# A change to a kernel

A Trainium2 kernel in raw Bass. Each change is traced through the code before it is run; then its result is given, and at the end why.

## The kernel

This version passes the check below. Parts that the changes do not touch are left out, as marked.

~~~python
from contextlib import ExitStack
import concourse.bass as bass
from concourse import mybir
ALU = mybir.AluOpType
ACT = mybir.ActivationFunctionType
F32 = mybir.dt.float32
F16 = mybir.dt.float16
I32 = mybir.dt.int32
AX_X = mybir.AxisListType.X
P = 128
LN_EPS = 1e-5
BN_EPS = 1e-5
SUM_SCALE = 2.0 ** 60
X_SCALE = 2.0 ** 4
W0_SCALE = 2.0 ** 8
ADJ_SCALE = 2.0 ** 10
X1_SCALE = 2.0 ** 8
SPAN = 16
B_LAG = 10
C_LAG = 14
class Slot:
    def __init__(self, p, r, total, span=SPAN):
        self.p, self.r, self.total, self.span = p, r, total, span
        self.fixed = isinstance(p, int)
    def live(self, lag=0):
        return not self.fixed or 0 <= self.span * self.p + self.r - lag < self.total
    def mod(self, m, lag=0):
        return (self.r - lag) % m
    def div(self, m, lag=0):
        return self.p * (self.span // m) + (self.r - lag) // m
    def count(self, per=1, plus=0, lag=0):
        return self.p * (self.span * per) + (per * (self.r - lag) + plus)
def wait(eng, sem, value):
    if isinstance(value, int) and value <= 0:
        return
    eng.wait_ge(sem, value)
def held(eng, value):
    return value if isinstance(value, int) else eng.to_reg(value)
def gnn_program(nc, x, adj, mean_rel, prec_rel, w0, router_w, router_b, expert_w, gamma, beta, x1_spill,
                out_spill, out):
    NB, NR, D = x.shape
    NK = mean_rel.shape[0]
    E = expert_w.shape[0]
    T = NR // P
    C = D // P
    G = 4
    HALF = NR // 2
    TILES = NB * T
    KW = D // NK
    assert T == 8 and C == 4 and NK == 4 and HALF == 512 and KW == P and TILES % SPAN == 0
    with ExitStack() as ctx:
        def sb(name, shape, dt=F32):
            return ctx.enter_context(nc.sbuf_tensor(name, shape, dt))
        def sem(name):
            return ctx.enter_context(nc.semaphore(name))
        def sems(name, n):
            return [sem(f"{name}{i}") for i in range(n)]
        adj_in = sb("adj_in", [P, 2, NR])
        x_in = sb("x_in", [P, T, D])
# ... lines 60 to 66 left out
        zT = sb("zT", [P, 2, C, HALF])
        o_stage = sb("o_stage", [P, 2, HALF])
# ... lines 69 to 77 left out
        y_stat = sb("y_stat", [P, 2, 6])
# ... lines 79 to 108 left out
        b_scale = sb("b_scale", [P, NB, C])
        b_bias = sb("b_bias", [P, NB, C])
        ps_adjT = ctx.enter_context(nc.psum_tensor("ps_adjT", [P, 2, 512], F32))
        ps_xT = ctx.enter_context(nc.psum_tensor("ps_xT", [P, 512], F32))
        ps_h = ctx.enter_context(nc.psum_tensor("ps_h", [P, 512], F32))
        ps_z = ctx.enter_context(nc.psum_tensor("ps_z", [P, 2, 512], F32))
        ps_o = ctx.enter_context(nc.psum_tensor("ps_o", [P, 512], F32))
        ps_s = ctx.enter_context(nc.psum_tensor("ps_s", [P, 512], F32))
# ... lines 117 to 119 left out
        o_stored = sems("o_stored", 2)
        x1_stored = sems("x1_stored", 2)
# ... lines 122 to 124 left out
        pe_adjT, pe_xT, pe_h, pe_z, pe_o = (sem(f"pe_{k}") for k in ("adjT", "xT", "h", "z", "o"))
        pe_mean, pe_score, pe_w0, pe_hot, pe_back = (sem(f"pe_{k}") for k in ("mean", "score", "w0", "hot", "back"))
        act_sq, act_w, act_adjT, act_xT = (sem(f"act_{k}") for k in ("sq", "w", "adjT", "xT"))
        act_ln, act_rec, act_z, act_o = (sem(f"act_{k}") for k in ("ln", "rec", "z", "o"))
        act_lnv, act_rstd, act_bn, act_relu = (sem(f"act_{k}") for k in ("lnv", "rstd", "bn", "relu"))
        act_lnv2, act_rstd2, act_out = (sem(f"act_{k}") for k in ("lnv2", "rstd2", "out"))
        dve_tot, dve_ws, dve_y, dve_stat, dve_mv = (sem(f"dve_{k}") for k in ("tot", "ws", "y", "stat", "mv"))
        dve_x1, dve_ostat, dve_omv, dve_meanT = (sem(f"dve_{k}") for k in ("x1", "ostat", "omv", "meanT"))
        dve_routing, dve_oagg = sem("dve_routing"), sem("dve_oagg")
        dve_route, dve_const, dve_w0, dve_bn = (sem(f"dve_{k}") for k in ("route", "const", "w0", "bn"))
        dve_y2, dve_stat2, dve_mv2 = (sem(f"dve_{k}") for k in ("y2", "stat2", "mv2"))
        pool_nmr = sem("pool_nmr")
        dve_xT, dve_adjT = sem("dve_xT"), sem("dve_adjT")
        pool_const, pool_hi, pool_x1 = sem("pool_const"), sem("pool_hi"), sem("pool_x1")
        o_back, x1_back, y_stored = sems("o_back", 4), sems("x1_back", 4), sems("y_stored", 4)
        wgt_flat = wgt[:].rearrange("p a k n -> p (a k n)")
        adjT_flat = adjT[:].rearrange("p a h t n -> p (a h t n)").bitcast(F32)
        x1p_flat = x1p[:].rearrange("p a h t n -> p (a h t n)").bitcast(F32)
        bn_a = tot[:, 0, 0:2 * NB * C * E]
        BUF = T * D
        areas = [wgt_flat[:, 0:BUF], x_in[:].rearrange("p t n -> p (t n)"),
                 adjT_flat[:, 0:BUF], adjT_flat[:, BUF:2 * BUF],
                 wgt_flat[:, BUF:2 * BUF], x1p_flat[:, 0:BUF],
                 adjT_flat[:, 2 * BUF:3 * BUF], adjT_flat[:, 3 * BUF:4 * BUF]]
        o_buf = [areas[2 * i].rearrange("p (c n) -> p c n", c=C) for i in range(4)]
        y_buf = [areas[2 * i + 1].rearrange("p (t n) -> p t n", t=T) for i in range(4)]
        ps_y = [ps_adjT[:, 0, :], ps_adjT[:, 1, :], ps_xT[:], ps_h[:]]
        PAIRS = TILES // SPAN
        LAST = TILES + C_LAG + 1
        def run_slots(eng, body):
            for r in range(SPAN):
                body(Slot(0, r, TILES))
            with eng.Fori(1, PAIRS) as p:
                for r in range(SPAN):
                    body(Slot(p, r, TILES))
            for n in range(TILES, LAST):
                body(Slot(PAIRS, n - TILES, TILES))
        def run_steps(eng, body, last):
            for i in range(4):
                body(Slot(0, i, NB, 4))
            with eng.Fori(1, NB // 4) as q:
                for i in range(4):
                    body(Slot(q, i, NB, 4))
            for i in range(last):
                body(Slot(NB // 4, i, NB, 4))
        def batch_of(s, lag=0):
            return NB - 1 if s.fixed and 4 * s.p + s.r == lag else s.count(1, plus=-1, lag=lag)
        def kept(unit):
            return unit.fixed and SPAN * unit.p + unit.r - (C_LAG + 1) >= TILES - T
        def out_unit(s):
            half, k = s.mod(T, C_LAG + 1) // 4, s.mod(4, C_LAG + 1)
            return o_buf[0][:, k, half * HALF:(half + 1) * HALF] if kept(s) else o_stage[:, k % 2, :]
        BN_VAR, BN_DONE = 10, 18
        block = ctx.enter_context(nc.Block())
        @block.sync
        def _(sp):
            sp.dma_start(neg_mu[:], mean_rel.rearrange("(o k) -> o k", o=1).broadcast_to([P, NK])).then_inc(const_landed, 16)
            sp.dma_start(neg_alpha[:], prec_rel.rearrange("(o k) -> o k", o=1).broadcast_to([P, NK])).then_inc(const_landed, 16)
            def load_adj(s, ahead):
                squared = held(sp, s.count(4, plus=4 * (ahead - 1)))
                transposed = held(sp, s.count(2, plus=2 * (ahead - 1)))
                wait(sp, act_sq, squared)
                wait(sp, pe_adjT, transposed)
                k = s.mod(2, -ahead)
                src = adj.rearrange("b (t p) n -> (b t) p n", p=P)[s.count(1, plus=ahead)]
                sp.dma_start(adj_in[:, k, :], src).then_inc(adj_landed[k], 16)
            def load_x(s, ahead):
                if s.mod(G, T - ahead) == 0 and s.live(T - ahead):
                    split = held(sp, s.count(1, plus=G, lag=T - ahead))
                    stored = held(sp, s.div(T, T - ahead) * 16 + 16)
                    wait(sp, pool_x1, split)
                    wait(sp, x1_stored[s.mod(T, T - ahead) // G], stored)
                k = s.mod(T, -ahead)
                src = x.rearrange("b (t p) n -> (b t) p n", p=P)[s.count(1, plus=ahead)]
                sp.dma_start(x_in[:, k, :], src).then_inc(x_landed[k], 16)
            for k in range(2):
                sp.dma_start(adj_in[:, k, :], adj[0, k * P:(k + 1) * P, :]).then_inc(adj_landed[k], 16)
                sp.dma_start(x_in[:, k, :], x[0, k * P:(k + 1) * P, :]).then_inc(x_landed[k], 16)
                if k == 0:
                    sp.dma_start(wgt[:, 1, :, 0:D], w0.rearrange("n o d -> o n d")).then_inc(w0_landed, 16)
            sp.dma_start(rw[:], router_w.rearrange("(c p) e -> p c e", p=P)).then_inc(const_landed, 16)
            sp.dma_start(rb[:], router_b.rearrange("(o e) -> o e", o=1)).then_inc(const_landed, 16)
            def body(s):
                fetch = s.mod(T, C_LAG) == 0 and s.live(C_LAG)
                if fetch:
                    routed = held(sp, s.div(T, C_LAG) + 1)
                    used = held(sp, s.count(1, lag=C_LAG))
                    wait(sp, dve_route, routed)
                    wait(sp, pe_o, used)
                if s.live(-2):
                    load_x(s, 2)
                if fetch:
                    m = s.mod(2 * T, C_LAG) // T
                    e = sp.value_load(sc_int[0:1, m:m + 1], min_val=0, max_val=E - 1)
                    sp.dma_start(w_sel[:], expert_w.rearrange("e (c p) k -> e p c k", p=P)[e]).then_inc(w_landed, 16)
                if s.live(-2):
                    load_adj(s, 2)
            for r in range(SPAN):
                body(Slot(0, r, TILES))
            with sp.Fori(1, PAIRS - 1) as p:
                for r in range(SPAN):
                    body(Slot(p, r, TILES))
            for n in range(TILES - SPAN, LAST):
                body(Slot(n // SPAN, n % SPAN, TILES))
            def last_pass(s):
                if s.live():
                    i, b = s.mod(4), batch_of(s)
                    first = s.fixed and s.p == 0
                    load = not (first and i == 0)
                    if load:
                        if first:
                            sp.wait_ge(pe_z, TILES if i == 3 else TILES - T)
                            if i == 2:
                                sp.wait_ge(dve_ws, NK * TILES)
                        else:
                            sp.wait_ge(pe_back, s.count(T, lag=3))
                            if i > 0:
                                sp.wait_ge(o_back[i], s.div(4) * 16)
                        for k in range(2):
                            sp.wait_ge(o_stored[k], s.count(64))
                            sp.wait_ge(x1_stored[k], s.count(16))
                        sp.dma_start(o_buf[i], out_spill.rearrange("b (c p) n -> b p c n", p=P)[b]).then_inc(o_back[i], 16)
                if s.live(4):
                    j = s.mod(4)
                    for g in range(2):
                        sp.wait_ge(act_out, s.count(T, plus=(g + 1) * G, lag=4))
                        dst = out.rearrange("b (g t p) n -> b g p t n", g=2, p=P)[batch_of(s, 4), g]
                        sp.dma_start(dst, y_buf[j][:, g * G:(g + 1) * G, :]).then_inc(y_stored[j], 16)
                if s.live() and load:
                    if not first:
                        sp.wait_ge(y_stored[i], s.div(4) * 32)
                        if i > 0:
                            sp.wait_ge(x1_back[i], s.div(4) * 16)
                    sp.dma_start(y_buf[i], x1_spill.rearrange("b (t p) n -> b p t n", p=P)[b]).then_inc(x1_back[i], 16)
            run_steps(sp, last_pass, 4)
            for i in range(4):
                sp.wait_ge(y_stored[i], NB // 4 * 32)
        @block.gpsimd
        def _(pool):
            nc.gpsimd.memset(ident[:], 0.0).then_inc(pool_const, 1)
            pool.wait_ge(pool_const, 1)
            nc.gpsimd.affine_select(out=ident[:], in_=ident[:], compare_op=ALU.not_equal, fill=1.0, base=0,
                                    pattern=[[-1, P]], channel_multiplier=1).then_inc(pool_const, 1)
            nc.gpsimd.iota(iota_i[:], pattern=[[1, E]], base=0, channel_multiplier=0).then_inc(pool_const, 1)
            with nc.allow_non_contiguous_dma("two small transposed tables"):
                for k in range(C):
                    pool.dma_start(gamT[:, :, k], gamma[:, k * P:(k + 1) * P].rearrange("e p -> p e")).then_inc(bn_landed, 16)
                    pool.dma_start(betT[:, :, k], beta[:, k * P:(k + 1) * P].rearrange("e p -> p e")).then_inc(bn_landed, 16)
            def body(s):
                if s.mod(G) == 1 and s.live(G + 1):
                    pool.wait_ge(dve_x1, s.count(1, lag=1))
                    g = s.mod(SPAN, G + 1) // G
                    h, m = g % 2, g // 2
                    if h == 0:
                        wait(pool, pe_z, s.count(1, plus=-T, lag=G + 1))
                    dst = x1_spill.rearrange("b (g t p) n -> (b g) p t n", g=2, p=P)[s.div(G, G + 1)]
                    pool.dma_start(dst, x_in[:, h * G:(h + 1) * G, :]).then_inc(x1_stored[h], 16)
                    for t in range(h * G, (h + 1) * G):
                        nc.gpsimd.tensor_scalar(x1p[:, m, 0, t, :], x_in[:, t, :], 1.0, 1.0, ALU.mult,
                                                ALU.mult).then_inc(pool_hi, 1)
                        pool.wait_ge(pool_hi, s.count(1, plus=t - h * G + 1, lag=G + 1))
                        nc.gpsimd.tensor_tensor(x1p[:, m, 1, t, :], x_in[:, t, :], x1p[:, m, 0, t, :],
                                                ALU.subtract).then_inc(pool_x1, 1)
                if s.live(C_LAG + 1) and not kept(s):
                    pool.wait_ge(act_o, s.count(1, plus=1, lag=C_LAG + 1))
                    k = s.mod(4, C_LAG + 1)
                    half = s.mod(T, C_LAG + 1) // 4
                    dst = out_spill.rearrange("b (c p) n -> b c p n", p=P)[
                        s.div(T, C_LAG + 1), k, :, half * HALF:(half + 1) * HALF]
                    pool.dma_start(dst, o_stage[:, k % 2, :]).then_inc(o_stored[k % 2], 16)
            run_slots(pool, body)
            def shifts(s):
                for g in range(2):
                    r = s.mod(2) * 2 + g
                    pool.wait_ge(act_rstd2, s.count(2, plus=g + 1))
                    wait(pool, act_out, s.count(T, plus=g * G, lag=2) + G)
                    nc.gpsimd.tensor_tensor(r_nmr[:, r, :], r_mv[:, r, :, 0], r_std[:, r, :], ALU.mult).then_inc(pool_nmr, 1)
                    pool.wait_ge(pool_nmr, s.count(4, plus=2 * g + 1))
                    nc.gpsimd.tensor_scalar(r_nmr[:, r, :], r_nmr[:, r, :], -1.0, 1.0, ALU.mult, ALU.mult).then_inc(pool_nmr, 1)
            run_steps(pool, shifts, 0)
        @block.scalar
        def _(act):
            nc.scalar.preload_act_table_set("natural_log_exp_and_others")
            act.wait_ge(dve_const, 2)
            def body(s):
                if s.live(C_LAG + 1):
                    k = s.mod(4, C_LAG + 1)
                    act.wait_ge(pe_o, s.count(1, plus=1, lag=C_LAG + 1))
                    if kept(s):
                        act.wait_ge(dve_ws, NK * TILES)
                    else:
                        wait(act, o_stored[k % 2], s.div(2, C_LAG + 1) * 16)
                        wait(act, dve_ostat, s.count(1, lag=C_LAG + 1))
                    nc.scalar.activation(out_unit(s), ps_o[:], ACT.Copy).then_inc(act_o, 1)
                if s.live():
                    a, m = s.mod(2), s.mod(2)
                    act.wait_ge(adj_landed[a], s.div(2) * 16 + 16)
                    wait(act, dve_ws, s.count(NK, plus=-NK))
                    if s.fixed and s.p == 0 and s.r == 1:
                        act.wait_ge(pe_w0, C)
                    def square(k):
                        nc.scalar.activation(wgt[:, m, k, :], adj_in[:, a, :], ACT.Square,
                                             bias=neg_mu[:, k:k + 1]).then_inc(act_sq, 1)
                    def weigh(k):
                        act.wait_ge(act_sq, s.count(4, plus=k + 1))
                        nc.scalar.activation(wgt[:, m, k, :], wgt[:, m, k, :], ACT.Exp,
                                             scale=neg_alpha[:, k:k + 1]).then_inc(act_w, 1)
                    square(0)
                    square(1)
                    act.wait_ge(pe_xT, s.count(1, plus=1))
                    wait(act, pe_h, s.count(1, plus=-1))
                    nc.scalar.activation(xT[:, m, 0, :, :].rearrange("p c n -> p (c n)"), ps_xT[:],
                                         ACT.Copy, scale=X_SCALE).then_inc(act_xT, 1)
                    weigh(0)
                    weigh(1)
# ... lines 340 to 344 left out
                    if t % 4 == 0:
                        wait(act, pe_z, s.count(1, plus=-12))
                    for h in range(2):
                        act.wait_ge(pe_adjT, s.count(2, plus=h + 1))
                        nc.scalar.activation(adjT[:, b, 0, 4 * h:4 * h + 4, t * P:(t + 1) * P],
                                             ps_adjT[:, h, :].rearrange("p (c n) -> p c n", c=4),
                                             ACT.Copy, scale=ADJ_SCALE).then_inc(act_adjT, 1)
                if s.live(B_LAG):
                    u, half, k = s.mod(2, B_LAG), s.mod(T, B_LAG) // 4, s.mod(4, B_LAG)
                    act.wait_ge(pe_z, s.count(1, plus=1, lag=B_LAG))
                    if k == 0:
                        wait(act, pe_o, s.count(1, plus=-4, lag=B_LAG))
                    nc.scalar.activation(zT[:, half, k, :], ps_z[:, u, :], ACT.Copy,
                                         scale=1.0 / (ADJ_SCALE * X1_SCALE)).then_inc(act_z, 1)
                if s.mod(G) == 0 and s.live(G):
                    g = s.mod(2 * G, G) // G
                    act.wait_ge(dve_mv, s.count(1))
                    nc.scalar.activation(ln_var[:], y_mv[:, g, :, 1], ACT.Ln, bias=eps_x1[:, 0:1],
                                         scale=X1_SCALE ** -2).then_inc(act_lnv, 1)
                    act.wait_ge(act_lnv, s.div(G))
                    nc.scalar.activation(rstd[:, g, :], ln_var[:], ACT.Exp, scale=-0.5).then_inc(act_rstd, 1)
                if s.live():
                    act.wait_ge(dve_tot, s.count(3, plus=3))
                    nc.scalar.activation(tot[:, m, :], tot[:, m, :], ACT.Ln, scale=SUM_SCALE).then_inc(act_ln, 1)
                    act.wait_ge(act_ln, s.count(1, plus=1))
                    nc.scalar.activation(tot[:, m, :], tot[:, m, :], ACT.Exp, scale=-1.0).then_inc(act_rec, 1)
            run_slots(act, body)
            act.wait_ge(dve_bn, BN_VAR)
            nc.scalar.activation(e_lnv[:], e_sq[:], ACT.Ln, bias=eps_bn[:, 0:1]).then_inc(act_bn, 1)
            act.wait_ge(act_bn, 1)
            nc.scalar.activation(e_scale[:], e_lnv[:], ACT.Exp, scale=-0.5).then_inc(act_bn, 1)
            act.wait_ge(dve_bn, BN_DONE)
            def relu(s, chunks):
                if s.live():
                    i = s.mod(4)
                    if chunks[0] == 0:
                        if s.fixed and s.p == 0 and i == 0:
                            act.wait_ge(act_o, TILES)
                        else:
                            act.wait_ge(o_back[i], s.div(4) * 16 + (16 if i else 0))
                    at = batch_of(s) * C
                    for k in chunks:
                        nc.scalar.activation(o_buf[i][:, k, :], o_buf[i][:, k, :], ACT.Relu,
                                             bias=b_bias[:].rearrange("p b c -> p (b c)")[:, bass.ds(at + k, 1)],
                                             scale=b_scale[:].rearrange("p b c -> p (b c)")[:, bass.ds(at + k, 1)],
                                             ).then_inc(act_relu, 1)
            def scales(s, lag, g):
                if s.live(lag):
                    r = s.mod(2, lag) * 2 + g
                    act.wait_ge(dve_mv2, s.count(T, plus=(g + 1) * G, lag=lag))
                    nc.scalar.activation(r_var[:, r, :], r_mv[:, r, :, 1], ACT.Ln, bias=eps_out[:, 0:1]).then_inc(act_lnv2, 1)
                    act.wait_ge(act_lnv2, s.count(2, plus=g + 1, lag=lag))
                    nc.scalar.activation(r_std[:, r, :], r_var[:, r, :], ACT.Exp, scale=-0.5).then_inc(act_rstd2, 1)
            def norm(s, lag, g, tiles):
                if s.live(lag):
                    i, r = s.mod(4, lag), s.mod(2, lag) * 2 + g
                    act.wait_ge(pool_nmr, s.count(4, plus=2 * g + 2, lag=lag))
                    for t in tiles:
                        row = y_buf[i][:, g * G + t, :]
                        nc.scalar.activation(row, row, ACT.Identity, bias=r_nmr[:, r, t:t + 1],
                                             scale=r_std[:, r, t:t + 1]).then_inc(act_out, 1)
            def rows(s):
                relu(s, (0, 1))
                scales(s, 2, 1)
                relu(s, (2, 3))
                norm(s, 2, 1, range(0, 3))
                scales(s, 1, 0)
                norm(s, 2, 1, range(3, 4))
                norm(s, 1, 0, range(0, 4))
            run_steps(act, rows, 2)
        @block.vector
        def _(dve):
            v = nc.vector
            v.memset(ones[:], 1.0)
            v.memset(ones_h[:], 1.0)
            v.memset(eps_x1[:], LN_EPS * X1_SCALE ** -2)
# ... lines 421 to 431 left out
            for c in range(C):
# ... lines 433 to 435 left out
                v.scalar_tensor_tensor(out=w0T[:, 1, c, :], in0=ps_adjT[:, c % 2, :], scalar=W0_SCALE,
                                       in1=w0T[:, 0, c, :], op0=ALU.mult, op1=ALU.subtract).then_inc(dve_w0, 1)
            def body(s):
                m, j, t = s.mod(2), s.mod(2, 1), s.mod(T, 1)
                if s.live():
# ... lines 441 to 446 left out
                if s.live(1):
                    dve.wait_ge(dve_y, s.count(1))
                    v.bn_stats(y_stat[:, j, :], x_in[:, t, :]).then_inc(dve_stat, 1)
                if s.live():
                    dve.wait_ge(act_w, s.count(4, plus=3))
# ... lines 452 to 458 left out
                if s.live(1):
                    if not s.live():
                        dve.wait_ge(dve_stat, s.count(1))
                    v.bn_aggr(y_mv[:, s.mod(2 * G, 1) // G, s.mod(G, 1), :], y_stat[:, j, :]).then_inc(dve_mv, 1)
                if s.live():
                    b, t = s.mod(2 * T) // T, s.mod(T)
# ... lines 465 to 470 left out
                if s.live(C_LAG + 1):
                    half, k = s.mod(T, C_LAG + 1) // 4, s.mod(4, C_LAG + 1)
                    m = s.mod(2 * T, C_LAG + 1) // T
                    dve.wait_ge(act_o, s.count(1, plus=1, lag=C_LAG + 1))
                    v.bn_stats(o_stat[:, m, k, half, :], out_unit(s)).then_inc(dve_ostat, 1)
                    if half == 1 and k == 3:
# ... lines 477 to 514 left out
                    def step(ins, k):
                        ins.then_inc(dve_routing, 1)
                        dve.wait_ge(dve_routing, n0 + k)
# ... lines 518 to 528 left out
            def then(ins):
                done[0] += 1
                ins.then_inc(dve_bn, 1)
                dve.wait_ge(dve_bn, done[0])
            dve.wait_ge(pe_hot, 1)
            then(v.tensor_copy(hot[:], ps_s[:, 64:64 + NB * E].rearrange("p (b e) -> p b e", b=NB)))
            dve.wait_ge(dve_omv, NB)
            mean = o_mv[:, :, :, 0]
            then(v.tensor_tensor(bn_a[:, 0:NB * C].rearrange("p (b c) -> p b c", b=NB), mean, mean, ALU.mult))
# ... lines 538 to 572 left out
                                     bn_a[:, 0:C * NB * E].rearrange("p (c b e) -> p c b e", c=C, b=NB),
                                     AX_X, ALU.add))
            assert done[0] == BN_DONE
            def rows(s):
                for t in range(T):
                    if s.live():
                        i = s.mod(4)
                        if t == 0:
                            if s.fixed and s.p == 0 and i == 0:
                                dve.wait_ge(dve_x1, TILES)
                            else:
                                dve.wait_ge(x1_back[i], s.div(4) * 16 + (16 if i else 0))
                        row = y_buf[i][:, t, :]
                        dve.wait_ge(pe_back, s.count(T, plus=t + 1))
                        v.tensor_tensor(row, ps_y[t % 4], row, ALU.add).then_inc(dve_y2, 1)
                    one, two = (1 if t < 1 else 0), (1 if t < 2 else 0)
                    if s.live(two):
                        dve.wait_ge(dve_stat2, s.count(T, plus=t - 1))
                        if (t - 2) % G == 0:
                            wait(dve, act_out, s.count(T, plus=t - 2 - 3 * G))
                    if s.live(one):
                        dve.wait_ge(dve_y2, s.count(T, plus=t))
                        wait(dve, dve_mv2, s.count(T, plus=t - 2))
                        v.bn_stats(y_stat[:, (t - 1) % 2, :], y_buf[s.mod(4, one)][:, (t - 1) % T, :]).then_inc(dve_stat2, 1)
                    elif s.live(two):
                        v.memset(pad[:], 0.0)
                    if s.live(two):
                        v.bn_aggr(r_mv[:, s.mod(2, two) * 2 + (t - 2) % T // G, (t - 2) % G, :], y_stat[:, t % 2, :]).then_inc(dve_mv2, 1)
                    if not s.live() and t == 1:
                        return
            run_steps(dve, rows, 1)
        @block.tensor
        def _(pe):
            te = nc.tensor
            PARTS = ((0, 0), (0, 1), (1, 0))
            pe.wait_ge(pool_const, 2)
            pe.wait_ge(w0_landed, 16)
            for c in range(C):
                if c >= 2:
                    pe.wait_ge(dve_w0, 2 * c)
                for n in range(NK):
                    last = te.transpose(ps_adjT[:, c % 2, n * P:(n + 1) * P],
                                        wgt[:, 1, n, c * P:(c + 1) * P], ident[:])
                last.then_inc(pe_w0, 1)
            pe.wait_ge(dve_w0, 2 + 2 * C)
            pe.wait_ge(dve_const, 3)
            def body(s):
                if s.live():
                    a, m = s.mod(2), s.mod(2)
                    pe.wait_ge(adj_landed[a], s.div(2) * 16 + 16)
                    for h in range(2):
                        wait(pe, dve_adjT, s.count(2, plus=h - 1))
                        for c in range(4):
                            j = 4 * h + c
                            last = te.transpose(ps_adjT[:, h, c * P:(c + 1) * P], adj_in[:, a, j * P:(j + 1) * P], ident[:])
                        last.then_inc(pe_adjT, 1)
                    pe.wait_ge(x_landed[s.mod(T)], s.div(T) * 16 + 16)
                    wait(pe, dve_xT, s.count(1))
                    for c in range(C):
                        last = te.transpose(ps_xT[:, c * P:(c + 1) * P], x_in[:, s.mod(T), c * P:(c + 1) * P], ident[:])
                    last.then_inc(pe_xT, 1)
                if s.live(B_LAG):
                    b, half, k = s.mod(2 * T, B_LAG) // T, s.mod(T, B_LAG) // 4, s.mod(4, B_LAG)
                    if s.mod(T, B_LAG) == 0:
                        pe.wait_ge(pool_x1, s.count(1, plus=T, lag=B_LAG))
                        pe.wait_ge(dve_adjT, s.count(2, plus=2 * T, lag=B_LAG))
                        wait(pe, dve_route, s.div(T, B_LAG))
                        for c in range(C):
                            for t in range(T):
                                for part in range(2):
                                    last = te.matmul(ps_s[:, c:c + 1], x1p[:, b, part, t, c * P:(c + 1) * P],
                                                     ones_h[:, 0:1], start=(t + part == 0),
                                                     stop=(t == T - 1 and part == 1))
                        last.then_inc(pe_mean, 1)
                    wait(pe, act_z, s.count(1, plus=-1, lag=B_LAG))
                    for t in range(T):
                        for i, (left, right) in enumerate(PARTS):
                            last = te.matmul(ps_z[:, s.mod(2, B_LAG), :], x1p[:, b, left, t, k * P:(k + 1) * P],
                                             adjT[:, b, right, t, half * HALF:(half + 1) * HALF],
                                             start=(t + i == 0), stop=(t == T - 1 and i == 2))
                    last.then_inc(pe_z, 1)
                if s.live(C_LAG):
                    half, k = s.mod(T, C_LAG) // 4, s.mod(4, C_LAG)
                    if s.mod(T, C_LAG) == 0:
                        pe.wait_ge(w_landed, s.div(T, C_LAG) * 16 + 16)
                    if k == 0:
                        pe.wait_ge(act_z, s.count(1, plus=4, lag=C_LAG))
                    wait(pe, act_o, s.count(1, lag=C_LAG))
                    for c in range(C):
                        last = te.matmul(ps_o[:], w_sel[:, c, k * P:(k + 1) * P], zT[:, half, c, :],
                                         start=(c == 0), stop=(c == C - 1))
                    last.then_inc(pe_o, 1)
                if s.live():
                    pe.wait_ge(dve_xT, s.count(1, plus=1))
                    wait(pe, dve_y, s.count(1))
                    for c in range(C):
                        for i, (left, right) in enumerate(PARTS):
                            last = te.matmul(ps_h[:], xT[:, s.mod(2), left, c, :], w0T[:, right, c, :],
                                             start=(c + i == 0), stop=(c == C - 1 and i == 2))
                    last.then_inc(pe_h, 1)
                if s.mod(T) == 3 and s.live(T):
                    pe.wait_ge(dve_meanT, s.div(T))
                    for c in range(C):
                        last = te.matmul(ps_s[0:1, 8:8 + E], meanT[:, c:c + 1], rw[:, c, :],
                                         start=(c == 0), stop=(c == C - 1))
                    last.then_inc(pe_score, 1)
            run_slots(pe, body)
            pe.wait_ge(dve_route, NB)
            te.matmul(ps_s[:, 64:64 + NB * E], ones[0:1, :], hot_row[:].rearrange("o b e -> o (b e)"),
                      start=True, stop=True).then_inc(pe_hot, 1)
            def rows(s):
                i = s.mod(4)
                pe.wait_ge(act_relu, s.count(C, plus=C))
                for t in range(T):
                    wait(pe, dve_y2, s.count(T, plus=t - 3))
                    for c in range(C):
                        last = te.transpose(ps_y[t % 4][:, c * P:(c + 1) * P], o_buf[i][:, c, t * P:(t + 1) * P], ident[:])
                    last.then_inc(pe_back, 1)
            run_steps(pe, rows, 0)
_INS = ['x', 'adj', 'L0_gnn_mean_relation', 'L0_gnn_precision_relation', 'L0_gnn_W', 'L1_gnn_router_w',
        'L1_gnn_router_b', 'L1_gnn_expert_w', 'L1_gnn_bn_gamma', 'L1_gnn_bn_beta']
def kernel(**inputs):
    import numpy as _np
    import concourse.bacc as _bacc
    from concourse import mybir as _mybir
    from concourse.bass_utils import run_bass_kernel_spmd as _run
    nc = _bacc.Bacc("TRN2", target_bir_lowering=False, num_devices=1)
    arrays, args = {}, []
    for name in _INS:
        a = _np.ascontiguousarray(inputs[name])
        arrays[f"in_{name}_dram"] = a
        args.append(nc.dram_tensor(f"in_{name}_dram", a.shape, _mybir.dt.from_np(a.dtype), kind="ExternalInput").ap())
    nb, rows, width = inputs['x'].shape
    x1_spill = nc.dram_tensor("x1_spill", (nb, rows, width), F32, kind="Internal").ap()
    out_spill = nc.dram_tensor("out_spill", (nb, width, rows), F32, kind="Internal").ap()
    out = nc.dram_tensor("out_0_dram", (nb, rows, width), F32, kind="ExternalOutput").ap()
    gnn_program(nc, *args, x1_spill, out_spill, out)
    r = _run(nc, [arrays], core_ids=[0])
    return r.results[0]["out_0_dram"]
~~~

## The check

Each version is built for the chip and then run in the instruction-level simulator with its race detector on. The run must end, and the outputs must be finite and agree with the reference within bounds. A version can fail by a data race, a semaphore race, a deadlock, NaN or inf, wrong values, a read of memory that it has not written, or a refusal by the build. The simulator fills memory that was never written with NaN and refuses most reads of bytes that still belong to an earlier tile. The race detector takes semaphore waits and drains, with what follows from them, as order. Queue order serves between TensorE's matmuls and transposes, except in the row-tile case below; on another engine it does not order a compute instruction's write after an earlier compute instruction's read, whatever the distance. It also counts as data races, when nothing orders them, two engines on one PSUM bank and 32-partition quadrant, reads included; two matmuls from different row tiles of one tiling mode into one bank and quadrant; and two Pool instructions in which different Q7 cores both read or both write the same 16 partitions, the cores being counted from each operand's start partition. A wait on an engine's compute instruction covers its earlier compute instructions. Most reads of SBUF or PSUM bytes last written under another tensor's name are refused, padding included.

## Change 1, to the kernel above

~~~diff
--- before.py
+++ after.py
@@ -15,6 +15,7 @@
 W0_SCALE = 2.0 ** 8
 ADJ_SCALE = 2.0 ** 10
 X1_SCALE = 2.0 ** 8
+RING = 5
 SPAN = 16
 B_LAG = 10
 C_LAG = 14
@@ -136,18 +137,19 @@
         pool_nmr = sem("pool_nmr")
         dve_xT, dve_adjT = sem("dve_xT"), sem("dve_adjT")
         pool_const, pool_hi, pool_x1 = sem("pool_const"), sem("pool_hi"), sem("pool_x1")
-        o_back, x1_back, y_stored = sems("o_back", 4), sems("x1_back", 4), sems("y_stored", 4)
+        o_back, x1_back, y_stored = (sems(name, RING) for name in ("o_back", "x1_back", "y_stored"))
         wgt_flat = wgt[:].rearrange("p a k n -> p (a k n)")
         adjT_flat = adjT[:].rearrange("p a h t n -> p (a h t n)").bitcast(F32)
         x1p_flat = x1p[:].rearrange("p a h t n -> p (a h t n)").bitcast(F32)
         bn_a = tot[:, 0, 0:2 * NB * C * E]
         BUF = T * D
-        areas = [wgt_flat[:, 0:BUF], x_in[:].rearrange("p t n -> p (t n)"),
-                 adjT_flat[:, 0:BUF], adjT_flat[:, BUF:2 * BUF],
-                 wgt_flat[:, BUF:2 * BUF], x1p_flat[:, 0:BUF],
-                 adjT_flat[:, 2 * BUF:3 * BUF], adjT_flat[:, 3 * BUF:4 * BUF]]
-        o_buf = [areas[2 * i].rearrange("p (c n) -> p c n", c=C) for i in range(4)]
-        y_buf = [areas[2 * i + 1].rearrange("p (t n) -> p t n", t=T) for i in range(4)]
+        areas = [(wgt_flat[:, BUF:2 * BUF], x_in[:].rearrange("p t n -> p (t n)")),
+                 (wgt_flat[:, 0:BUF], adjT_flat[:, 0:BUF]),
+                 (adjT_flat[:, BUF:2 * BUF], x1p_flat[:, 0:BUF]),
+                 (adjT_flat[:, 2 * BUF:3 * BUF], adjT_flat[:, 3 * BUF:4 * BUF]),
+                 (x1p_flat[:, BUF:2 * BUF], zT[:].rearrange("p h c n -> p (h c n)"))]
+        o_buf = [o.rearrange("p (c n) -> p c n", c=C) for o, _ in areas]
+        y_buf = [y.rearrange("p (t n) -> p t n", t=T) for _, y in areas]
         ps_y = [ps_adjT[:, 0, :], ps_adjT[:, 1, :], ps_xT[:], ps_h[:]]
         PAIRS = TILES // SPAN
         LAST = TILES + C_LAG + 1
@@ -159,21 +161,22 @@
                     body(Slot(p, r, TILES))
             for n in range(TILES, LAST):
                 body(Slot(PAIRS, n - TILES, TILES))
-        def run_steps(eng, body, last):
-            for i in range(4):
-                body(Slot(0, i, NB, 4))
-            with eng.Fori(1, NB // 4) as q:
-                for i in range(4):
-                    body(Slot(q, i, NB, 4))
-            for i in range(last):
-                body(Slot(NB // 4, i, NB, 4))
+        def run_steps(body, last):
+            for n in range(NB + last):
+                body(Slot(0, n, NB, NB))
         def batch_of(s, lag=0):
-            return NB - 1 if s.fixed and 4 * s.p + s.r == lag else s.count(1, plus=-1, lag=lag)
-        def kept(unit):
-            return unit.fixed and SPAN * unit.p + unit.r - (C_LAG + 1) >= TILES - T
+            n = s.r - lag
+            return NB - 1 - n if n < 2 else n - 2
+        def landed(sems_, s, lag=0):
+            return sems_[s.mod(RING, lag)], s.div(RING, lag) * 16 + (16 if s.mod(RING, lag) else 0)
+        def kept(s):
+            return s.fixed and s.p == PAIRS
         def out_unit(s):
             half, k = s.mod(T, C_LAG + 1) // 4, s.mod(4, C_LAG + 1)
-            return o_buf[0][:, k, half * HALF:(half + 1) * HALF] if kept(s) else o_stage[:, k % 2, :]
+            if kept(s):
+                pair = 0 if s.div(T, C_LAG + 1) == NB - 1 else 1
+                return o_buf[pair][:, k, half * HALF:(half + 1) * HALF]
+            return o_stage[:, k % 2, :]
         BN_VAR, BN_DONE = 10, 18
         block = ctx.enter_context(nc.Block())
         @block.sync
@@ -227,38 +230,40 @@
             for n in range(TILES - SPAN, LAST):
                 body(Slot(n // SPAN, n % SPAN, TILES))
             def last_pass(s):
-                if s.live():
-                    i, b = s.mod(4), batch_of(s)
-                    first = s.fixed and s.p == 0
-                    load = not (first and i == 0)
-                    if load:
-                        if first:
-                            sp.wait_ge(pe_z, TILES if i == 3 else TILES - T)
-                            if i == 2:
-                                sp.wait_ge(dve_ws, NK * TILES)
-                        else:
-                            sp.wait_ge(pe_back, s.count(T, lag=3))
-                            if i > 0:
-                                sp.wait_ge(o_back[i], s.div(4) * 16)
-                        for k in range(2):
-                            sp.wait_ge(o_stored[k], s.count(64))
-                            sp.wait_ge(x1_stored[k], s.count(16))
-                        sp.dma_start(o_buf[i], out_spill.rearrange("b (c p) n -> b p c n", p=P)[b]).then_inc(o_back[i], 16)
-                if s.live(4):
-                    j = s.mod(4)
+                n, b = s.r, batch_of(s)
+                i = s.mod(RING)
+                if n == 1:
+                    sp.wait_ge(o_stored[0], (TILES - 2 * T) * 8 + 16)
+                    sp.wait_ge(dve_ws, NK * (TILES - 1))
+                    sp.dma_start(o_buf[i][:, 0, 0:HALF], out_spill[b, 0:P, 0:HALF]).then_inc(o_back[i], 16)
+                elif 1 < n < NB:
+                    if n < RING:
+                        sp.wait_ge(pe_z, TILES - T if n == 2 else TILES)
+                    else:
+                        sp.wait_ge(pe_back, (n - RING + 1) * T)
+                        wait(sp, *landed(o_back, s, RING))
+                    for k in range(2):
+                        sp.wait_ge(o_stored[k], (b + 1) * T * 8)
+                    sp.dma_start(o_buf[i], out_spill.rearrange("b (c p) n -> b p c n", p=P)[b]).then_inc(o_back[i], 16)
+                if s.live(RING):
                     for g in range(2):
-                        sp.wait_ge(act_out, s.count(T, plus=(g + 1) * G, lag=4))
-                        dst = out.rearrange("b (g t p) n -> b g p t n", g=2, p=P)[batch_of(s, 4), g]
-                        sp.dma_start(dst, y_buf[j][:, g * G:(g + 1) * G, :]).then_inc(y_stored[j], 16)
-                if s.live() and load:
-                    if not first:
-                        sp.wait_ge(y_stored[i], s.div(4) * 32)
-                        if i > 0:
-                            sp.wait_ge(x1_back[i], s.div(4) * 16)
+                        sp.wait_ge(act_out, s.count(T, plus=(g + 1) * G, lag=RING))
+                        dst = out.rearrange("b (g t p) n -> b g p t n", g=2, p=P)[batch_of(s, RING), g]
+                        sp.dma_start(dst, y_buf[i][:, g * G:(g + 1) * G, :]).then_inc(y_stored[i], 16)
+                if 0 < n < NB:
+                    if n >= RING:
+                        sp.wait_ge(y_stored[i], 32)
+                        wait(sp, *landed(x1_back, s, RING))
+                    elif n == 4:
+                        sp.wait_ge(pe_o, TILES)
+                    elif n == 1:
+                        sp.wait_ge(pe_z, TILES - T)
+                    for k in range(2):
+                        sp.wait_ge(x1_stored[k], (b + 1) * 16)
                     sp.dma_start(y_buf[i], x1_spill.rearrange("b (t p) n -> b p t n", p=P)[b]).then_inc(x1_back[i], 16)
-            run_steps(sp, last_pass, 4)
-            for i in range(4):
-                sp.wait_ge(y_stored[i], NB // 4 * 32)
+            run_steps(last_pass, RING)
+            for i in range(RING):
+                sp.wait_ge(y_stored[i], len(range(i, NB, RING)) * 32)
         @block.gpsimd
         def _(pool):
             nc.gpsimd.memset(ident[:], 0.0).then_inc(pool_const, 1)
@@ -301,7 +306,7 @@
                     nc.gpsimd.tensor_tensor(r_nmr[:, r, :], r_mv[:, r, :, 0], r_std[:, r, :], ALU.mult).then_inc(pool_nmr, 1)
                     pool.wait_ge(pool_nmr, s.count(4, plus=2 * g + 1))
                     nc.gpsimd.tensor_scalar(r_nmr[:, r, :], r_nmr[:, r, :], -1.0, 1.0, ALU.mult, ALU.mult).then_inc(pool_nmr, 1)
-            run_steps(pool, shifts, 0)
+            run_steps(shifts, 0)
         @block.scalar
         def _(act):
             nc.scalar.preload_act_table_set("natural_log_exp_and_others")
@@ -311,7 +316,7 @@
                     k = s.mod(4, C_LAG + 1)
                     act.wait_ge(pe_o, s.count(1, plus=1, lag=C_LAG + 1))
                     if kept(s):
-                        act.wait_ge(dve_ws, NK * TILES)
+                        act.wait_ge(dve_ws, NK * (TILES if s.div(T, C_LAG + 1) == NB - 1 else TILES - 1))
                     else:
                         wait(act, o_stored[k % 2], s.div(2, C_LAG + 1) * 16)
                         wait(act, dve_ostat, s.count(1, lag=C_LAG + 1))
@@ -376,17 +381,14 @@
             act.wait_ge(dve_bn, BN_DONE)
             def relu(s, chunks):
                 if s.live():
-                    i = s.mod(4)
+                    i = s.mod(RING)
                     if chunks[0] == 0:
-                        if s.fixed and s.p == 0 and i == 0:
-                            act.wait_ge(act_o, TILES)
-                        else:
-                            act.wait_ge(o_back[i], s.div(4) * 16 + (16 if i else 0))
-                    at = batch_of(s) * C
+                        wait(act, act_o, TILES if s.r < 2 else 0)
+                        wait(act, *landed(o_back, s))
                     for k in chunks:
                         nc.scalar.activation(o_buf[i][:, k, :], o_buf[i][:, k, :], ACT.Relu,
-                                             bias=b_bias[:].rearrange("p b c -> p (b c)")[:, bass.ds(at + k, 1)],
-                                             scale=b_scale[:].rearrange("p b c -> p (b c)")[:, bass.ds(at + k, 1)],
+                                             bias=b_bias[:, batch_of(s), k:k + 1],
+                                             scale=b_scale[:, batch_of(s), k:k + 1],
                                              ).then_inc(act_relu, 1)
             def scales(s, lag, g):
                 if s.live(lag):
@@ -397,7 +399,7 @@
                     nc.scalar.activation(r_std[:, r, :], r_var[:, r, :], ACT.Exp, scale=-0.5).then_inc(act_rstd2, 1)
             def norm(s, lag, g, tiles):
                 if s.live(lag):
-                    i, r = s.mod(4, lag), s.mod(2, lag) * 2 + g
+                    i, r = s.mod(RING, lag), s.mod(2, lag) * 2 + g
                     act.wait_ge(pool_nmr, s.count(4, plus=2 * g + 2, lag=lag))
                     for t in tiles:
                         row = y_buf[i][:, g * G + t, :]
@@ -411,7 +413,7 @@
                 scales(s, 1, 0)
                 norm(s, 2, 1, range(3, 4))
                 norm(s, 1, 0, range(0, 4))
-            run_steps(act, rows, 2)
+            run_steps(rows, 2)
         @block.vector
         def _(dve):
             v = nc.vector
@@ -576,13 +578,10 @@
             def rows(s):
                 for t in range(T):
                     if s.live():
-                        i = s.mod(4)
                         if t == 0:
-                            if s.fixed and s.p == 0 and i == 0:
-                                dve.wait_ge(dve_x1, TILES)
-                            else:
-                                dve.wait_ge(x1_back[i], s.div(4) * 16 + (16 if i else 0))
-                        row = y_buf[i][:, t, :]
+                            wait(dve, dve_x1, TILES if s.r == 0 else 0)
+                            wait(dve, *landed(x1_back, s))
+                        row = y_buf[s.mod(RING)][:, t, :]
                         dve.wait_ge(pe_back, s.count(T, plus=t + 1))
                         v.tensor_tensor(row, ps_y[t % 4], row, ALU.add).then_inc(dve_y2, 1)
                     one, two = (1 if t < 1 else 0), (1 if t < 2 else 0)
@@ -593,14 +592,14 @@
                     if s.live(one):
                         dve.wait_ge(dve_y2, s.count(T, plus=t))
                         wait(dve, dve_mv2, s.count(T, plus=t - 2))
-                        v.bn_stats(y_stat[:, (t - 1) % 2, :], y_buf[s.mod(4, one)][:, (t - 1) % T, :]).then_inc(dve_stat2, 1)
+                        v.bn_stats(y_stat[:, (t - 1) % 2, :], y_buf[s.mod(RING, one)][:, (t - 1) % T, :]).then_inc(dve_stat2, 1)
                     elif s.live(two):
                         v.memset(pad[:], 0.0)
                     if s.live(two):
                         v.bn_aggr(r_mv[:, s.mod(2, two) * 2 + (t - 2) % T // G, (t - 2) % G, :], y_stat[:, t % 2, :]).then_inc(dve_mv2, 1)
                     if not s.live() and t == 1:
                         return
-            run_steps(dve, rows, 1)
+            run_steps(rows, 1)
         @block.tensor
         def _(pe):
             te = nc.tensor
@@ -681,14 +680,14 @@
             te.matmul(ps_s[:, 64:64 + NB * E], ones[0:1, :], hot_row[:].rearrange("o b e -> o (b e)"),
                       start=True, stop=True).then_inc(pe_hot, 1)
             def rows(s):
-                i = s.mod(4)
+                i = s.mod(RING)
                 pe.wait_ge(act_relu, s.count(C, plus=C))
                 for t in range(T):
                     wait(pe, dve_y2, s.count(T, plus=t - 3))
                     for c in range(C):
                         last = te.transpose(ps_y[t % 4][:, c * P:(c + 1) * P], o_buf[i][:, c, t * P:(t + 1) * P], ident[:])
                     last.then_inc(pe_back, 1)
-            run_steps(pe, rows, 0)
+            run_steps(rows, 0)
 _INS = ['x', 'adj', 'L0_gnn_mean_relation', 'L0_gnn_precision_relation', 'L0_gnn_W', 'L1_gnn_router_w',
         'L1_gnn_router_b', 'L1_gnn_expert_w', 'L1_gnn_bn_gamma', 'L1_gnn_bn_beta']
 def kernel(**inputs):
~~~

### Trace

1. Hunks, in order.
   - `RING = 5`; `o_back`, `x1_back`, `y_stored` grow to five semaphores each.
   - `areas` becomes five pairs over wgt, x_in, adjT, x1p, zT.
   - `run_steps` is unrolled as `Slot(0, n, NB, NB)`; `batch_of` gives NB-1, NB-2, 0, 1, ...; `landed` is new; `kept` becomes slot group `PAIRS`; `out_unit` picks pair 0 or 1.
   - SP `last_pass` is rewritten.
   - ACT: kept wait, relu waits and plain indices, norm modulus.
   - DVE: row waits and moduli. PE: modulus. Pool: call only.

2. Which units are kept? `run_slots` ends with `Slot(PAIRS, n - TILES, TILES)`, r = 0..14. At lag 15 these are units TILES-15..TILES-1. `s.div(T, 15)` = 2*PAIRS + (r-15)//8. For r = 0 that is NB-2, for r = 6 (-9//8 = -2) NB-2, for r = 7 NB-1. So pair 1 takes seven units of batch NB-2, pair 0 all eight of NB-1. Unit TILES-16 (p = PAIRS-1, r = 15) is half 0, k = 0 and still goes through `o_stage[:, 0]` to the spill. The n = 1 load `o_buf[i][:, 0, 0:HALF]` from `out_spill[b, 0:P, 0:HALF]` with b = NB-2 brings back exactly that piece. The seven ACT writes touch other bytes.

3. Store counts. Spilled units are 0..TILES-16. `o_stored[0]` ends at (TILES-16)*8+16, which is the n = 1 wait. `o_stored[1]` ends at (TILES-16)*8. For b up to NB-3 the wait is (b+1)*64, at most (NB-2)*64 = (TILES-16)*8, so it is reachable. Can a later store fill the count of an earlier one? ACT waits `o_stored[k % 2]` at div(2)*16 before rewriting the stage, and Pool issues only after `act_o`; one store per semaphore is in flight.

4. Sizes and owners. BUF = 4096 floats. wgt halves are m = 0 and m = 1. adjT of one batch parity is 2*BUF; x1p of one parity is 2*8*512 fp16 = BUF floats. zT is 2*4*512 floats = BUF. All views stay within their tensors, and keep their tensor names.

5. Pair 1's o area is wgt[0], last used by tile TILES-2 (even). The wait is NK*(TILES-1), four per tile through TILES-2. ACT's own reuse wait `s.count(NK, plus=-NK)` uses the same threshold for tile s-2. Pair 0's o area is wgt[1], used by tile TILES-1, and waits NK*TILES from slot TILES+7. DVE has no need of those later ACT slots to finish tile TILES-1, so no cycle appears. The SP load at n = 1 has the same `dve_ws` wait.

6. The other first fills.
   - y_buf[1] = adjT[0] first half: `pe_z >= TILES - T`, the end of even batch NB-2.
   - o_buf[2] = adjT[0] second half and y_buf[2] = x1p[0]: the same value, waited at n = 2. PE issues the mean matmuls of that batch earlier, and `pe_z` covers them.
   - Pair 3 = adjT[1], o_buf[4] = x1p[1]: `pe_z >= TILES`.
   - y_buf[4] = zT: last read by the expert matmul, `pe_o >= TILES` at n == 4.
   Pool and DVE writers of these areas are behind PE's `pool_x1` and `dve_adjT` waits.

7. Ring counts by hand. `landed(o_back, s)`: n = 0 gives 0 and is skipped; n = 1 gives 16; n = 5 gives o_back[0] at 16; n = 6 gives o_back[1] at 32. Loads on o_back[0] occur at 5 (and at 10 if NB exceeds 10), on o_back[1] at 1 and 6, so they agree. With lag RING, n = 5 gives 0, n = 6 gives 16. `pe_back >= (n - 4)*8` covers the PE reads of step n-5. x1_back follows the same table.

8. Is `sp.wait_ge(y_stored[i], 32)` enough? At n = 5..9 slot i has had exactly one pair of stores, 32. At n = 10 it would have had two pairs, and 32 would not wait for the store just issued. The constant counts all of the slot's stores only if NB <= 10. NB is not printed. It is a multiple of 4 by the old final pass, and `2*NB*C*E` must fit tot. The old `Fori(1, NB // 4)` would run one trip at NB = 8 and three at 16. Full unrolling and the literal fit NB = 8, where n ends at 7 for loads. This stays the main doubt.

9. Does the five-deep ring stall? SP at n = 5 waits for `pe_back >= 8`, then `act_out` of step 0. The second half of step 0 is normalised in ACT step 2, which needs loads n = 1, 2 only. At n = 6 ACT step 3 is needed, loaded already. Stores run for n-5 in 0..NB-1, so SP runs to n = NB+4. The final waits `len(range(i, NB, RING)) * 32` equal 64 for i = 0..2 and 32 for i = 3, 4 at NB = 8.

10. Is y_buf[0] = x_in free for DVE in step 0? Pool's stores of batch NB-1 read x_in, the last one issued in slot TILES+1. The printed lines never wait `x1_stored` at NB*16: SP's largest value is (NB-1)*16. Before the change, ACT waited on Pool stores issued after that slot; now the last Pool store ACT waits on is in slot TILES-3. The Trainium skill (DMA page) says DMAs of one queue are not ordered by completion, so that was no real order before either, and y_buf[0] is unchanged. A wait may sit in the DVE lines left out before `BN_DONE`; that cannot be settled here.

11. Can `x1_stored >= (NB-1)*16` be met by a later store? `load_x` for batch NB-1 waits the store of batch NB-2 before its bytes are replaced, and the next store needs those tiles. Closed.

12. Relu and statistics. DVE reads kept units after `act_o`; ACT overwrites them only after `dve_bn >= BN_DONE`. `b_bias[:, batch_of(s), k:k + 1]` is a [P, 1] scalar for batch 0..NB-1. PE reads after `act_relu`. DVE's lagged `y_buf[s.mod(RING, one)]` picks the previous step's buffer. `out` rows use `batch_of(s, RING)`, the same order as the loads. Values agree.

13. Weighing. Placement, counts and order agree wherever lines are printed. The riskiest new access is the partial load into wgt[0] at n = 1, closed by `dve_ws` at NK*(TILES-1) and `o_stored[0]`. Two doubts remain: the literal 32, if NB exceeds 10, and the unseen wait for the last x1 stores. NB = 8 seems the likelier reading, so the forecast is a pass, with a data race as the alternative.

Verdict before the run: it passes the check (chance of passing: 66 in 100).

### Result

The version failed with a data race.

~~~text
RaceCondition: Single-core race (core 0)
WRITE(x_in) without proper synchronization with prior op READ(x_in) that updates x1_stored1 to 128, but this WRITE only waited on x1_stored1 >= 112. The prior op is SDMA packets on SWDGE queue 0 (qPoolDynamic) engines 0,1,2,3,4,5,6,7,8,9,10,11,12,13,14,15 (#72 on engine 0).
Prior Instruction I-1019 :  PL DMACopy wait:S[dve_x1]>=64 out=[dt.float32@x1_spill_set+3932160:[[512, 128], [65536, 4], [1, 512]]] in=[dt.float32@x_in_set+2048:[[4096, 128], [512, 4], [1, 512]]] queue=qPoolDynamic mode=Copy oob_is_err=True cce_op=AluOpType.bypass single_packet=False ant_dge_precooked=False  update:S[x1_stored1]+=16
Current Instruction I-4485 : DVE TensorTensor wait:S[pe_back]>=5 out=[dt.float32@x_in_set+2048:[[4096, 128], [1, 512]]] in=[dt.float32@ps_adjT_set:[[1024, 128], [1, 512]], dt.float32@x_in_set+2048:[[4096, 128], [1, 512]]] op=AluOpType.add  update:S[dve_y2]++1
~~~

## Trying a fix

Step 10 named this fault: the Pool store I-1019 reads x_in and raises x1_stored1 to 128, while the DVE add I-4485 has only 112 behind it. The repair must put NB * 16 on both x1_stored semaphores before DVE's first row in place.

~~~diff
--- before.py
+++ after.py
@@ -581,4 +581,6 @@
                         if t == 0:
                             wait(dve, dve_x1, TILES if s.r == 0 else 0)
+                            for k in range(2):
+                                wait(dve, x1_stored[k], NB * 16 if s.r == 0 else 0)
                             wait(dve, *landed(x1_back, s))
                         row = y_buf[s.mod(RING)][:, t, :]
~~~

Each x1_stored semaphore receives one store of 16 per batch, so 128 is its final value at NB = 8 and can be reached. Pool issues the last store in slot TILES+1 without needing any DVE row, so no cycle arises. ACT's in-place norm follows the DVE add and inherits the order. The literal 32 on y_stored fits eight batches. A second race in the five-buffer ring, hidden by this one, is the remaining risk. Chance of passing: 87 in 100.

The patched version passed the check.

The pass confirms that waiting for the last x1 store ends the reported race, a cure; it was not run on a chip. "NB * 16 on both" asks more than the fault needs: the `x1_stored[0]` store, issued in slot 61, is already covered by ACT's `o_stored` wait for unit 48. The wait on `x1_stored[1]` could stand at t == 4. As patched, the rows t = 0 to 3 also wait for that store, which does not read their bytes.

## Why change 1 failed

The overwrite must be ordered after the store's read, by a wait on its own semaphore or on one that covers it. Within a ring, a later packet's write follows an earlier packet's read, and by the Trainium skill's DMA page all 16 SWDGE engines post. Before the change, ACT's wait for unit 52 covered unit 50's store, issued after the x1 store in slot 65.

On a chip, only batch 7's spill could be spoiled, which SP never loads.

The trace in hindsight. Step 10 found the pair and the moved last store, then dropped it: "that was no real order before either". It applied the rule that later DMAs may finish first, but what mattered was a later increment against an earlier read, which one ring does order. The printed line `wait(act, o_stored[k % 2], s.div(2, C_LAG + 1) * 16)` carried that order, and the new `kept` removed it for units 49 to 55. The step then left room for a wait among unseen lines.

Step 13 therefore weighed a found fault as a mere doubt, and its claim that order agrees "wherever lines are printed" is false, since the lost wait is printed. The doubt of step 8 about the literal 32 is void: NB = 8, so no slot has a third load, and the patched version keeps that literal. Step 3's counts hold, and so does its check that one store per semaphore is in flight, but it did not ask what the removed stores had ordered.

To carry over. When a change stops some DMAs on a queue, check which earlier DMAs on it were covered only through the later ones' semaphores, and whether their source buffer is reused without its own wait.
